# A change to a kernel

A Trainium2 kernel in raw Bass. Each change is traced through the code before it is run; then its result is given, and at the end why.

## The inputs

The reference program's inputs, by name, type and shape:

~~~text
L0_attn_x: float32 [4, 1024, 128]
L0_attn_qkv_w: float32 [128, 384]
L0_attn_qkv_b: float32 [384]
L0_attn_out_w: float32 [128, 128]
L0_attn_out_b: float32 [128]
L0_ffn_router_w: float32 [8, 128]
L0_ffn_rg: float32 [8, 128, 512]
L0_ffn_ru: float32 [8, 128, 512]
L0_ffn_rd: float32 [8, 512, 128]
L0_ffn_sg: float32 [128, 1024]
L0_ffn_su: float32 [128, 1024]
L0_ffn_sd: float32 [1024, 128]
L1_attn_ln_gamma: float32 [128]
L1_attn_ln_beta: float32 [128]
L1_attn_Wq: float32 [128, 128]
L1_attn_bq: float32 [128]
L1_attn_Wk: float32 [128, 128]
L1_attn_bk: float32 [128]
L1_attn_Wv: float32 [128, 128]
L1_attn_bv: float32 [128]
L1_attn_Wo: float32 [128, 128]
L1_attn_bo: float32 [128]
L1_attn_mu: float32 [1, 1, 1, 1]
L1_ffn_wqkv: float32 [2, 128, 1536]
L1_ffn_q_scale: float32 [2, 64]
L1_ffn_k_scale: float32 [2, 64]
L1_ffn_wo: float32 [2, 512, 128]
L1_ffn_ln_g: float32 [2, 128]
L1_ffn_ln_b: float32 [2, 128]
L1_ffn_w1: float32 [2, 128, 682]
L1_ffn_b1: float32 [2, 682]
L1_ffn_w2: float32 [2, 341, 128]
L1_ffn_b2: float32 [2, 128]
L2_attn_g: float32 [1]
L2_attn_uv_w: float32 [640, 128]
L2_attn_gamma: float32 [2, 128]
L2_attn_beta: float32 [2, 128]
L2_attn_w_rel: float32 [255]
L2_attn_o_w: float32 [128, 256]
L2_attn_res_scale: float32 [128]
L2_ffn_router_w: float32 [8, 128]
L2_ffn_wg: float32 [8, 128, 512]
L2_ffn_wu: float32 [8, 128, 512]
L2_ffn_wd: float32 [8, 512, 128]
L3_attn_Wq: float32 [128, 128]
L3_attn_Wk: float32 [128, 128]
L3_attn_Wv: float32 [128, 128]
L3_attn_Wb: float32 [16, 128]
L3_attn_Wo: float32 [128, 128]
L3_attn_conv_q: float32 [128, 4]
L3_attn_conv_k: float32 [128, 4]
L3_attn_conv_v: float32 [128, 4]
L3_attn_o_norm_w: float32 [8]
L3_ffn_W1: float32 [128, 512]
L3_ffn_b1: float32 [512]
L3_ffn_quantum_phases: float32 [512]
L3_ffn_quantum_weights_real: float32 [512]
L3_ffn_quantum_weights_imag: float32 [512]
L3_ffn_W2: float32 [512, 128]
L3_ffn_b2: float32 [128]
~~~

## The kernel

This version passes the check below. Parts that the changes do not touch are left out, as marked.

~~~python
from contextlib import ExitStack
import numpy as np
import concourse.bass as bass
from concourse import mybir
F32 = mybir.dt.float32
BF16 = mybir.dt.bfloat16
I32 = mybir.dt.int32
ALU = mybir.AluOpType
ACT = mybir.ActivationFunctionType
AX = mybir.AxisListType.X
NT = 4096
NC = 32
NB = 4
T = 1024
# ... lines 15 to 18 left out
class Signal:
    def __init__(self, sem):
        self.sem, self.n, self.at = sem, 0, {}
    def up(self, key=None, by=1):
        self.n += by
        self.at[key] = self.n
        return self.sem, by
class Rehearsal:
    def then_inc(self, sem, by):
        return self
# ... lines 29 to 33 left out
class Lane:
    def __init__(self, op, met, real):
        self.op, self.met, self.real = op, met, real
    def wait_ge(self, signal, key=LAST):
        if key is LAST:
            count = signal.n
        else:
            count = signal.at[key] if self.real else signal.at.get(key, 0)
        if self.met.get(signal, 0) < count:
            self.met[signal] = count
            if self.real:
                self.op.wait_ge(signal.sem, count)
# ... lines 46 to 48 left out
    def take(self, e, bank, key, *until):
        for signal, event in self.until.get(bank, ()):
            e.wait_ge(signal, event)
        self.until[bank] = until
        self.of[key] = bank
        return bank
# ... lines 55 to 61 left out
class Core:
# ... lines 63 to 75 left out
    def stage(self, pe=None, act=None, dve=None, pool=None, sp=None, keep=()):
        start = {s: s.n for s in self.signals.values()}
        for name, s in self.signals.items():
            if name not in keep:
                s.at = {}
# ... lines 81 to 108 left out
def program(nc, a, out):
    ctx = ExitStack()
    with ctx:
        core = Core(nc, ctx)
        sb, dram, stage, sig = core.sb, core.dram, core.stage, core.sig
        PS = ctx.enter_context(nc.psum_tensor("PS", [128, 8, 512], F32))
        PM, PV, SC = sig("pe_products"), sig("pe_weighted"), sig("pe_scores")
        AC, PW = sig("act_done"), sig("act_weights")
        DV, DG = sig("dve_done"), sig("dve_gated")
# ... lines 118 to 122 left out
        XT = sb([128, NT])
# ... lines 124 to 128 left out
        def take(e, bank, key, *until):
            return core.banks.take(e, bank, key, *until)
# ... lines 131 to 163 left out
        def turn_pe(e, src, tag, ring, wait, evac, n=NC):
# ... lines 165 to 216 left out
        def attention(first, wq, wk, wv, bq, bk, bvb, wo, extra, load, row, mix=None, also=None):
            with ExitStack() as c:
# ... lines 219 to 224 left out
                Qx = [sb([128, 4, T], BF16, c) for _ in range(2)]
                Kx = [sb([128, 4, T], BF16, c) for _ in range(2)]
# ... lines 227 to 235 left out
                if first:
# ... lines 237 to 241 left out
                    mD = dram([NP, 2, 2, T], BF16)
# ... lines 243 to 246 left out
                qD = dram([2, NB, 3, 128, T], BF16)
# ... lines 248 to 259 left out
                BB = (bq, bk)
# ... lines 261 to 352 left out
                def const_rows(e):
                    e.wait_ge(DV, "ones")
                    for u in range(2):
                        for lo in (KP, 64 + KP):
                            for x, (dst, src, n) in enumerate(
                                    ((Kx, consts[0], 2),) if first else
                                    ((Kx, consts[0], 1), (Kx, consts[1], 1), (Kx, consts[2], 1), (Qx, consts[3], 3))):
                                at = lo + x % 3
                                e.op.dma_start(dst[u][at:at + n, :, :].rearrange("p h (a n) -> p (h a) n", a=2),
# ... lines 362 to 370 left out
                def pe(e):
# ... lines 372 to 386 left out
                    def score(bk, p, kb, side, hf, rows=KS):
                        j, lo = p % 4, 64 * side
                        return e.op.matmul(PS[:, bk, :], Kx[p // 4 % 2][lo:lo + rows, j, kb * 128:kb * 128 + 128],
                                           Qx[p // 4 % 2][lo:lo + rows, j, hf * 512:hf * 512 + 512], start=True,
                                           stop=True)
                    for what, *i in order():
                        if what == "qk":
# ... lines 394 to 396 left out
                            e.op.matmul(PS[:, bm, :], W[qi][x], XT[:, b * T + hf * 512:b * T + hf * 512 + 512],
                                        start=True, stop=True).then_inc(*PM.up((what, *i)))
                        elif what == "v":
                            b, kq = i
                            bm = take(e, ring.next(), (what, *i), (DV, (what, *i)))
                            for k in range(4):
                                x0 = b * T + (4 * kq + k) * 128
                                t = e.op.matmul(PS[:, bm, 128 * k:128 * k + 128], XT[:, x0:x0 + 128], wv,
# ... lines 405 to 417 left out
                        elif what == "step":
# ... lines 419 to 428 left out
                            SC.at["unit", p // 4] = SC.n
                        elif what == "tile":
                            p, ps, blk, ti = i
                            u0, nu = TILES[ti]
                            bk = 3 * (n % 2)
                            n += 1
                            if fills(p, 4 * ps + blk, ti):
                                bm = take(e, ring.next(), ("fill", *i))
                                e.op.matmul(PS[:, bm, 0:384], ident[:], XT[:, 0:384], start=True, stop=True)
                            take(e, bk, (what, *i), (AC if ps else PW, (what, *i)))
# ... lines 439 to 441 left out
                            for x in range(nu):
                                y = u0 + x
                                t = score(bk + x, p, 2 * blk + y // 4, y % 2, y // 2 % 2,
                                          KG if gated(p, ps) else KS)
                            t.then_inc(*SC.up((what, *i)))
                            SC.at["unit", p // 4] = SC.n
# ... lines 448 to 488 left out
                def act(e):
# ... lines 490 to 495 left out
                    for what, *i in order():
# ... lines 497 to 520 left out
                        elif what == "tile":
                            p, ps, blk, ti = i
                            u0, nu = TILES[ti]
                            bk = 3 * (n % 2)
# ... lines 525 to 537 left out
                            if gated(p, ps):
                                t = e.op.activation(dst, PS[:, bk:bk + nu, :], ACT.Sigmoid, scale=S8)
                            else:
                                t = e.op.activation(dst, PS[:, bk:bk + nu, :], ACT.Exp, scale=S8)
# ... lines 542 to 548 left out
                def dve(e):
                    def then():
                        e.wait_ge(DV)
                        return e.op
# ... lines 553 to 573 left out
                    for what, *i in order():
                        if what == "qk":
# ... lines 576 to 578 left out
                            if b == 0:
# ... lines 580 to 588 left out
                                else:
                                    e.op.tensor_scalar(QS[qi][hf][:], src, bb, None, ALU.add).then_inc(
                                        *DV.up((what, *i)))
                                    DV.at["sum", qi, hf] = DV.n
                                continue
# ... lines 594 to 695 left out
                def pool(e):
                    def then():
                        e.wait_ge(PO)
                        return e.op
# ... lines 700 to 707 left out
                    for what, *i in order():
# ... lines 709 to 719 left out
                        elif what == "split":
                            b, qi, hf = i
                            pt = part[hf]
                            if b == 0:
# ... lines 724 to 727 left out
                                continue
# ... lines 729 to 743 left out
                def sp(e):
# ... lines 745 to 751 left out
                    for what, *i in order():
                        if what == "split":
                            b, qi, hf = i
                            if b == 0:
# ... lines 756 to 763 left out
                                continue
# ... lines 765 to 810 left out
        class Mixture:
# ... lines 812 to 858 left out
            def route_pe(self, e):
                e.wait_ge(RT, "route")
                for k in range(NC):
                    t = e.op.matmul(PS[:, 3, 8 * k:8 * k + 8], XT[:, 128 * k:128 * k + 128], self.rw[:], start=True,
# ... lines 863 to 909 left out
                def then():
                    e.wait_ge(DV)
                    return e.op
# ... lines 913 to 1071 left out
            def experts(self, also_pool=None, also_sp=None):
                ws, WE, slots, YE = self.ws, self.WE, self.slots, self.YE
                with ExitStack() as c:
# ... lines 1075 to 1141 left out
                    def act(e):
                        for what, x in order():
                            if what == "up":
                                for f in range(4):
# ... lines 1146 to 1149 left out
                                    e.op.activation(SG[n % 3][:], PS[:, b:b + 2, 0:320], ACT.Silu).then_inc(
# ... lines 1151 to 1176 left out
        def shared_expert(mix, sg, su, sd, load):
            nf = 8
            with ExitStack() as c:
# ... lines 1180 to 1193 left out
                def pe(e):
# ... lines 1195 to 1198 left out
                    for what, j, f in order():
                        if what == "up":
                            xs = XT[:, 512 * j:512 * j + 512]
# ... lines 1202 to 1219 left out
                def act(e):
                    mix.route_act(e)
                    for what, j, f in order():
                        if what == "up":
# ... lines 1224 to 1227 left out
                            e.op.activation(SG[i % 4][:], PS[:, bank(("g", j, f)), :], ACT.Silu).then_inc(
# ... lines 1229 to 1249 left out
        def norm_twice(gb, load):
            with ExitStack() as c:
# ... lines 1252 to 1267 left out
                def dve(e):
                    def then():
                        e.wait_ge(DV)
                        return e.op
# ... lines 1272 to 1290 left out
                    turn_dve_scaled(e, XT, "xa", gb[:, 0:1], gb[:, 1:2])
# ... lines 1292 to 1306 left out
        def local_layers(ahead):
            Y, HT = XN, XT
# ... lines 1309 to 1312 left out
            with ExitStack() as c0:
# ... lines 1314 to 1339 left out
                def masks(e):
                    e.wait_ge(BAND, "w")
                    e.op.copy(idb[:], ident[:]).then_inc(*AC.up())
                    for m in range(2):
                        for lo, at in ((0, (64, 0)), (64, (64, 128))):
                            for w in range(2):
                                e.op.copy(BB[lo:lo + 64, m, :, 64 * w:64 * w + 64],
                                          band[lo:lo + 64, m, at[w]:at[w] + 64].unsqueeze(1).broadcast_to([64, 4, 64])
# ... lines 1348 to 1361 left out
                def local_attention(l):
                    Y, HT = XN, XT
                    QKB, VB, SB = 0, 2, 3
                    MOVED = [sig(f"values_moved{i}") for i in range(3)]
                    with ExitStack() as c:
# ... lines 1367 to 1513 left out
                        def act(e):
# ... lines 1515 to 1521 left out
                            for what, n in rounds(("proj", 1), ("v", 1), ("root", 2), ("pT", 5), ("scores", 4), ("qkT", 3),
# ... lines 1523 to 1526 left out
                                elif what == "proj":
                                    pair = PS[:, QKB:QKB + 2, :].rearrange("p a n -> p (a n)")
# ... lines 1529 to 1531 left out
                                    e.op.copy(QK[i][:], pair).then_inc(*AC.up(("qk", n)))
# ... lines 1533 to 1568 left out
                        def dve(e):
                            def then():
                                e.wait_ge(DV)
                                return e.op
# ... lines 1573 to 1577 left out
                            for b in range(NB):
                                e.op.memset(HT[64:128, T * b:T * b + 1], 0.0).then_inc(*DV.up())
# ... lines 1580 to 1586 left out
                            for what, n in rounds(("cos", 1), ("scores", 4), ("lengths", 3), ("pT", 5), ("y", 6), ("add", 1),
# ... lines 1588 to 1597 left out
                                elif what == "cos":
                                    pair = PS[:, QKB:QKB + 2, :].rearrange("p k (h d) -> p k h d", h=8)
                                    e.wait_ge(AC, ("qk", n))
                                    e.op.tensor_tensor(pair, pair, TC[:, n % 8, :, :].unsqueeze(2).broadcast_to([128, 2, 8, 64]),
# ... lines 1602 to 1825 left out
        def layer_two():
            sc = 128.0 ** -0.5
            with ExitStack() as c:
# ... lines 1829 to 1831 left out
                rope = sb([128, 2, T], c=c)
# ... lines 1833 to 1837 left out
                QKT = [sb([128, 2, T], c=c) for _ in range(2)]
# ... lines 1839 to 1841 left out
                with ExitStack() as c1:
# ... lines 1843 to 1862 left out
                    def act(e):
# ... lines 1864 to 1870 left out
                        turn_act(e, XT, "xn")
# ... lines 1872 to 1877 left out
                    def dve(e):
                        def then():
                            e.wait_ge(DV)
                            return e.op
# ... lines 1882 to 1902 left out
                        turn_dve(e, XT, "xn")
                        turn_dve(e, XST, "xs")
                    stage(pe=pe, act=act, dve=dve, sp=sp)
                def unit(bs):
                    route = bs[0] == 0
                    last = bs[-1]
                    with ExitStack() as c1:
                        UT = sb([128, 2, T], c=c1)
                        V2 = sb([128, 8, 256], c=c1)
                        BT = [sb([128, T], c=c1) for _ in range(2)]
                        KR = [sb([128, T], c=c1) for _ in range(3)]
                        OU = sb([128, 2, T], c=c1)
                        tmp = [sb([128, 512], c=c1) for _ in range(2)]
                        TT = [sb([128, T], c=c1) for _ in range(2)]
# ... lines 1917 to 1983 left out
                        def pe(e):
# ... lines 1985 to 1989 left out
                            for what, b, jb in order():
                                t0 = b * T
                                if what == "count":
                                    next(steps, None)
                                elif what in ("base", "u"):
                                    for x, q in enumerate((0, 128) if what == "u" else (512, 640)):
                                        for hf in range(2):
                                            bk = take(e, ring.next(), (what, b, x, hf), (AC, (what, b, x, hf)))
                                            e.op.matmul(PS[:, bk, :], w[:, q:q + 128],
                                                        XST[:, t0 + 512 * hf:t0 + 512 * hf + 512], start=True,
                                                        stop=True).then_inc(*PM.up((what, b, x, hf)))
                                elif what == "v":
                                    for j in range(8):
                                        bk = take(e, ring.next(), ("v", b, j), (AC, ("v", b, j)))
                                        e.op.matmul(PS[:, bk, 0:256], XST[:, t0 + 128 * j:t0 + 128 * j + 128],
                                                    w[:, 256:512], start=True, stop=True).then_inc(*PM.up(("v", b, j)))
                                elif what == "score":
                                    e.wait_ge(DV, ("turned", b, 1))
                                    for hf in range(2):
                                        edge = jb < 2 and hf
                                        bk = take(e, ring.next(), ("s", b, jb, hf),
                                                  (DV, ("edge", b, jb)) if edge else (AC, ("s", b, jb, hf)))
                                        e.op.matmul(PS[:, bk, :], QKT[b % 2][:, 1, 128 * jb:128 * jb + 128],
# ... lines 2013 to 2025 left out
                                elif what == "out":
                                    for j in range(2):
                                        bk = take(e, ring.next(), ("out", b, j), (DV, ("x", b, j)))
                                        e.wait_ge(DV, ("o", b, 1))
                                        for q in range(4):
                                            cs = slice((4 * j + q) * 128, (4 * j + q + 1) * 128)
                                            for x in range(2):
                                                t = e.op.matmul(PS[:, bk, q * 128:(q + 1) * 128], OU[:, x, cs],
                                                                ow[:, x, :], start=x == 0, stop=x == 1)
                                        t.then_inc(*PM.up(("out", b, j)))
                        def act(e):
                            for what, b, jb in order():
                                if what in ("base", "u"):
# ... lines 2039 to 2043 left out
                                    for x in range(2):
                                        for hf in range(2):
                                            e.wait_ge(PM, (what, b, x, hf))
                                            e.op.activation(dst[x][:, 512 * hf:512 * hf + 512],
                                                            PS[:, bank((what, b, x, hf)), :], ACT.Silu).then_inc(
# ... lines 2049 to 2051 left out
                                elif what == "v":
                                    if b > bs[0]:
                                        e.wait_ge(PM, ("apply", b - 1, 7))
                                    for j in range(8):
                                        e.wait_ge(PM, ("v", b, j))
                                        e.op.activation(V2[:, j, :], PS[:, bank(("v", b, j)), 0:256], ACT.Silu
# ... lines 2058 to 2076 left out
                            def then():
                                e.wait_ge(DV)
                                return e.op
# ... lines 2080 to 2086 left out
                                elif what == "turned":
                                    i = jb
                                    e.wait_ge(AC, ("base", b, 1, 1))
                                    if b > bs[0] + 1:
                                        e.wait_ge(PM, ("s", b - 2, 7, 1))
                                    then().tensor_scalar(TT[0][:], BT[0][:], gam[:, 4 * i:4 * i + 1],
                                                         gam[:, 4 * i + 1:4 * i + 2], ALU.mult, ALU.add).then_inc(
                                        *DV.up())
                                    then().tensor_tensor(TT[0][:], TT[0][:], rope[:, 0, :], ALU.mult).then_inc(
                                        *DV.up())
                                    then().tensor_scalar(TT[1][:], BT[1][:], gam[:, 4 * i + 2:4 * i + 3],
                                                         gam[:, 4 * i + 3:4 * i + 4], ALU.mult, ALU.add).then_inc(
                                        *DV.up())
                                    then().tensor_tensor(TT[1][:], TT[1][:], rope[:, 1, :], ALU.mult).then_inc(
                                        *DV.up())
                                    then().tensor_tensor(QKT[b % 2][:, i, :], TT[0][:], TT[1][:], ALU.add).then_inc(
                                        *DV.up(("turned", b, i)))
                                elif what == "score" and jb < 2:
                                    e.wait_ge(PM, ("s", b, jb, 1))
                                    if b > bs[0]:
                                        e.wait_ge(AC, ("s", b - 1, jb, 1))
                                    e.op.tensor_tensor(tmp[jb][:], PS[:, bank(("s", b, jb, 1)), :], wr[:, jb, :],
                                                       ALU.add).then_inc(*DV.up(("edge", b, jb)))
                                elif what == "gate":
                                    e.wait_ge(PM, ("apply", b, 7))
                                    if b > bs[0]:
                                        e.wait_ge(PM, ("out", b - 1, 1))
                                    for x in range(2):
                                        e.op.tensor_tensor(OU[:, x, :],
                                                           PS[:, 4 + 2 * x:6 + 2 * x, :].rearrange("p a n -> p (a n)"),
                                                           UT[:, x, :], ALU.mult).then_inc(*DV.up(("o", b, x)))
                                elif what == "out":
                                    for j in range(2):
                                        e.wait_ge(PM, ("out", b, j))
                                        xo = X[:, 8 * b + 4 * j:8 * b + 4 * j + 4, :]
                                        then().tensor_tensor(xo, rows4(bank(("out", b, j))), xo, ALU.add).then_inc(
                                            *DV.up(("x", b, j)))
                                elif what == "row":
                                    mix.combine(e, RB, jb)
                                    row_stats(e, jb)
                            for _ in steps:
                                pass
                        stage(pe=pe, act=act, dve=dve, pool=pool, sp=sp, keep=("route_in",))
                def residual(e):
                    e.wait_ge(GC)
                    for j in range(NC // 4):
                        e.wait_ge(PO)
                        e.op.tensor_tensor(XR[:], chunk4(XN, j), bc3(res[:], 4), ALU.mult).then_inc(*PO.up())
                        e.wait_ge(PO)
                        e.op.tensor_tensor(chunk4(X, j), chunk4(X, j), XR[:], ALU.add).then_inc(*PO.up())
                unit([0, 1, 2])
                mix.experts(residual)
                unit([3])
        def delta_net(ffn):
            C = 4
            NG = T // C
            G = 8
            NGR = NG // G
            HALF = NG // 2
            with ExitStack() as c:
                KL = sb([128, 8, C, NG], c=c)
                QL = sb([128, 8, C, NG], c=c)
                WV = sb([128, 12, C, NG], c=c)
                RK, EQ, BL = [sb([128, T], c=c) for _ in range(3)]
                XNf = XN[:].rearrange("p c f -> p (c f)")
                def flat3(t):
                    return t[:].rearrange("p d c n -> p d (c n)")
                def halves(b, m):
                    return slice(64 * m + 16 * b, 64 * m + 16 * b + 16)
                wo = sb([128, 128], c=c)
                nw = sb([128, 1], c=c)
                CW, OW = sig("conv_in"), sig("output_in")
                with ExitStack() as c1:
                    cv = sb([128, 3, 4], c=c1)
                    wb = sb([128, 32], c=c1)
                    WC = sb([128, 3, 4, 128], c=c1)
                    BO = sb([128, 2, 32], c=c1)
                    SP = sb([128, 3, T], c=c1)
                    GN = sb([128, 6, NG], c=c1)
                    NBt = sb([128, C, NG], c=c1)
# ... lines 2167 to 2172 stand in the diff
                    TMK = XNf[:, 0:8 * NG].rearrange("p (d n) -> p d n", d=8)
                    TMV = NH.rearrange("p (d n) -> p d n", d=4)
                    work = [(k, b) for k in (1, 2, 0) for b in range(NB)]
                    FT = [sig(f"front_in{i}") for i in range(3)]
                    GI, BI, KI, QI = sig("gram_in"), sig("beta_in"), sig("k_root_in"), sig("q_square_in")
                    at = {1: 0, 2: 3, 3: 5}
                    def pair(b):
                        return PS[:, b:b + 2, :].rearrange("p a n -> p (a n)")
                    def load_delta(e):
                        e.op.dma_start(w, a["L3w"]).then_inc(*CW.up("w", 16))
                        e.op.dma_start(cv[:], a["L3c"]).then_inc(*CW.up("w", 16))
                        ffn.load(e)
                        for m in range(2):
                            e.op.dma_start(wo[64 * m:64 * m + 64], a["L3o"].rearrange(
                                "(x m d) f -> m x d f", m=2, d=4)[m]).then_inc(*OW.up("w", 16))
                            e.op.dma_start(nw[64 * m:64 * m + 64], a["L3_attn_o_norm_w"][4 * m:4 * m + 4].unsqueeze(
                                0).broadcast_to([16, 4]).unsqueeze(2)).then_inc(*OW.up("w", 16))
                    norm_stage(X, XN, 1e-5, "n3", XT, counted=True, also_sp=load_delta)
                    def sp(e):
                        for n, (k, b) in enumerate(work):
                            e.wait_ge(AC, ("silu", n))
                            for m in range(2):
                                if k < 2:
                                    t = e.op.dma_start(flat3((QL, KL)[k])[halves(b, m)], SP[:, n % 3, :])
                                else:
                                    t = e.op.dma_start(flat3(WV)[halves(b, m), 8:12], SP[64 * m:64 * m + 64, n % 3, :])
                                t.then_inc(*FT[n % 3].up(n, 16))
                            if n == 3:
                                e.wait_ge(AC, "gram")
                                for m in range(2):
                                    for bb in range(NB):
                                        for x in range(2):
                                            lo = 32 * bb + 16 * x
                                            e.op.dma_start(GN[halves(bb, m), 3 * x:3 * x + 3, :],
                                                           BG[lo:lo + 16, 0:3 * NG]).then_inc(*GI.up("gram", 16))
                                e.wait_ge(DV, "root")
                                for m in range(2):
                                    for bb in range(NB):
                                        e.op.dma_start(RK[halves(bb, m)], NH[32 * bb:32 * bb + 16]).then_inc(
                                            *KI.up("root", 16))
                        e.wait_ge(DV, "squares")
                        e.wait_ge(PO, "bias")
                        for m in range(2):
                            for bb in range(NB):
                                e.op.dma_start(EQ[halves(bb, m)], SQ[32 * bb:32 * bb + 16]).then_inc(
                                    *QI.up("squares", 16))
                    def pe(e):
                        e.wait_ge(DV, "diagonals")
                        e.wait_ge(AC, "diagonals")
                        for k in range(3):
                            e.op.matmul(PS[:, k, :], ones, DG[:, k].rearrange("p j f -> p (j f)"), start=True,
                                        stop=True).then_inc(*PM.up(("taps", k)))
                        def squares(n, src):
                            k, b = work[n]
                            e.wait_ge(AC, ("square", n))
                            for hf in range(2):
                                t = e.op.matmul(PS[32 * b:32 * b + 32, 4 + hf, :], BO[:, 0, :],
                                                src[:, 512 * hf:512 * hf + 512], start=True, stop=True)
                            t.then_inc(*PM.up(("n2", n)))
                        def gram():
                            e.wait_ge(DV, ("products", 3))
                            for x in range(2):
                                for lo, hi in ((0, 512), (512, 768)):
                                    for b in range(NB):
                                        y = 6 * NG * b + 768 * x
# ... lines 2238 to 2247 stand in the diff
                                    lo = 0 if hf else s
                                    x0 = T * b + 512 * hf - s
                                    t = e.op.matmul(PS[:, bk + hf, lo:512], WC[:, k, j, :], XT[:, x0 + lo:x0 + 512],
                                                    start=j == 3, stop=j == 0)
                            t.then_inc(*PM.up(("p", n)))
                            if n == 3:
                                for b2 in range(NB):
                                    squares(b2, XNf[:, T * b2:T * b2 + T])
                                gram()
                            if n == 4:
                                e.wait_ge(AC, "sqrt")
                                for hf in range(2):
                                    for bb in range(NB):
                                        t = e.op.matmul(PS[32 * bb:32 * bb + 32, 4 + hf, :], wb[:],
                                                        XT[:, T * bb + 512 * hf:T * bb + 512 * hf + 512], start=True,
                                                        stop=True)
                                t.then_inc(*PM.up("beta"))
                            if n == 9:
                                e.wait_ge(AC, "beta")
                            if n > 8:
                                squares(n - 1, SQ)
                        squares(11, SQ)
                    def act(e):
                        e.wait_ge(CW)
                        for k in range(3):
                            for j in (1, 3):
                                e.op.activation(DG[:, k, j, :], ident[:], ACT.Copy, scale=cv[:, k, j:j + 1]).then_inc(
# ... lines 2275 to 2283 stand in the diff
                                    e.wait_ge(DV, ("products", n - 3))
# ... lines 2285 to 2292 stand in the diff
                                    *AC.up(("square", n)))
                            elif k == 0:
                                if n == 8:
                                    e.wait_ge(BI, "beta")
                                else:
                                    e.wait_ge(PM, ("n2", n - 1))
                                e.wait_ge(AC, ("silu", n))
                                e.op.activation(SQ, SP[:, n % 3, :], ACT.Square).then_inc(*AC.up(("square", n)))
                            if n == 3:
                                e.wait_ge(PM, ("n2", 3))
                                e.op.activation(NH, pair(4), ACT.Sqrt).then_inc(*AC.up("sqrt"))
                                e.wait_ge(PM, "gram")
                                e.op.copy(BG[:, 0:3 * NG], PS[:, 6:8, :].rearrange("p a n -> p (a n)")[:, 0:3 * NG]
                                          ).then_inc(*AC.up("gram"))
                            if n == 4:
                                e.wait_ge(PM, "beta")
                                e.op.activation(SQ.rearrange("p (c n) -> p c n", c=C),
                                                pair(4).rearrange("p (n c) -> p c n", c=C), ACT.Sigmoid).then_inc(
                                    *AC.up("beta"))
                                e.wait_ge(AC, "beta")
                                for m in range(2):
                                    for bb in range(NB):
                                        e.op.dma_start(BL[halves(bb, m)], SQ[32 * bb:32 * bb + 16]).then_inc(
                                            *BI.up("beta", 16))
                    def dve(e):
                        def then():
                            e.wait_ge(DV)
                            return e.op
                        e.op.memset(BO[:], 0.0).then_inc(*DV.up())
                        e.op.memset(ones, 1.0).then_inc(*DV.up())
                        e.wait_ge(DV)
                        for x in range(2):
                            e.op.tensor_reduce(BO[:, x, 16 * x:16 * x + 16], ident[:].rearrange("p (h d) -> p h d", d=8),
                                               AX, ALU.add).then_inc(*DV.up())
                        e.op.memset(wb[:], 0.0).then_inc(*DV.up())
                        e.wait_ge(CW)
                        for k in range(3):
                            for j in (0, 2):
                                e.op.tensor_scalar(DG[:, k, j, :], ident[:], cv[:, k, j:j + 1], None, ALU.mult
                                                   ).then_inc(*DV.up("diagonals"))
                        then().tensor_copy(wb[:, 0:16], w[:, 512:528]).then_inc(*DV.up())
                        for k in (1, 2, 0):
                            e.wait_ge(PM, ("taps", k))
                            wk = w[:, 128 * k:128 * k + 128]
                            rows = PS[:, k, :].rearrange("p (j f) -> p j f", j=4)
# ... lines 2338 to 2343 stand in the diff
                                           (rows, wk.unsqueeze(1).broadcast_to([128, 4, 128]))]
# ... lines 2345 to 2352 stand in the diff
                                lo = 6 * NG * b + NG * at[o]
                                e.op.tensor_tensor(PR[:, lo:lo + NG * (C - o)], k[:, NG * o:T], k[:, 0:NG * (C - o)],
                                                   ALU.mult).then_inc(*DV.up(("products", b)))
                        e.wait_ge(AC, "sqrt")
                        e.op.tensor_scalar(NH, NH, 1e-6, None, ALU.max).then_inc(*DV.up())
                        then().reciprocal(NH, NH).then_inc(*DV.up("root"))
                        rk = RK[:].rearrange("p (c n) -> p c n", c=C)
                        bl = BL[:].rearrange("p (c n) -> p c n", c=C)
                        e.wait_ge(KI, "root")
                        e.wait_ge(BI, "beta")
                        then().tensor_tensor(bl, bl, rk, ALU.mult).then_inc(*DV.up())
                        then().scalar_tensor_tensor(out=NBt[:], in0=bl, scalar=-1.0, in1=rk, op0=ALU.mult,
                                                    op1=ALU.mult).then_inc(*DV.up())
                        e.wait_ge(GI, "gram")
                        e.wait_ge(DV)
                        for o in (1, 2, 3):
                            gn = GN[:, at[o]:at[o] + C - o, :]
                            e.op.tensor_tensor(gn, gn, NBt[:, o:C, :], ALU.mult).then_inc(*DV.up())
                        for i in range(3):
                            e.wait_ge(FT[i], (3, 1, 2)[i])
                        e.op.tensor_tensor(WV[:, 0:8].rearrange("p d c n -> p d (c n)"), flat3(KL),
                                           NBt[:].rearrange("p c n -> p (c n)").unsqueeze(1).broadcast_to([128, 8, T]),
                                           ALU.mult).then_inc(*DV.up())
                        def solve(lo, hi, tm):
                            for j in range(C - 1):
                                for i in range(j + 1, C):
                                    g = GN[:, at[i - j] + j, :].unsqueeze(1).broadcast_to([128, hi - lo, NG])
                                    then().tensor_tensor(tm, WV[:, lo:hi, j, :], g, ALU.mult).then_inc(*DV.up())
                                    then().tensor_tensor(WV[:, lo:hi, i, :], WV[:, lo:hi, i, :], tm, ALU.add
                                                         ).then_inc(*DV.up())
                        solve(0, 8, TMK)
                        for i in range(3):
                            e.wait_ge(FT[i], (6, 7, 5)[i])
                        e.op.tensor_tensor(WV[:, 8:12].rearrange("p d c n -> p d (c n)"),
                                           WV[:, 8:12].rearrange("p d c n -> p d (c n)"),
                                           BL[:].unsqueeze(1).broadcast_to([128, 4, T]), ALU.mult).then_inc(*DV.up())
                        solve(8, 12, TMV)
                        e.wait_ge(PM, ("n2", 11))
                        then().tensor_scalar(SQ, pair(4), 1e-12, 8e-6, ALU.max, ALU.mult).then_inc(*DV.up("squares"))
                        for i in range(3):
                            e.wait_ge(FT[i], 9 + i)
                    stage(pe=pe, act=act, dve=dve, pool=ffn.bias_pool, sp=sp)
                PP = sb([128, 128], c=c)
                KS = [BL[:, 256 * i:256 * i + 256].rearrange("p (n d c) -> p n d c", n=G, d=8) for i in range(2)]
                NS = [BL[:, 512 + 256 * i:768 + 256 * i].rearrange("p (n c d) -> p n c d", n=G, c=C) for i in range(2)]
                UP = [sb([128, G, 4, C, 9], c=c) for _ in range(2)]
                SO = [sb([128, 4, C, G], c=c) for _ in range(2)]
                ON = sb([128, 4, T // 2], c=c)
                OF = sb([128, NB, T // 2], c=c)
                RS = RK[:].rearrange("p (c n) -> p c n", c=C)
                SHs = [XNf[:, i * G * 160:(i + 1) * G * 160] for i in range(2)]
                TO = XNf[:, 2 * G * 160:2 * G * 160 + G * 128]
                OIN = [sig(f"delta_in{i}") for i in range(3)]
                STORE = sig("stored")
                MAGIC, TURN, FW = ffn.MAGIC, ffn.TURN, ffn.FW
                w1, w2, b1, A, wb = ffn.w1, ffn.w2, ffn.b1, ffn.A, ffn.wb
                RT, ST = sb([128, 512], c=c), XNf[:, 2 * G * 160 + G * 128:NT]
                DC, DA = ring_s, stats[:].rearrange("p c s -> p (c s)")[:, 0:128]
                wbs, MG = sb([128, 4], c=c), sb([128, 2], c=c)
                HID, REST = 6, 7
                NEAR = 1 - 2e-6
                def hidden_rows(j, k):
                    if j < 5:
                        t = (ON[:].rearrange("p m n -> p (m n)"), OF[:].rearrange("p m n -> p (m n)"))[j % 2]
                        return t[:, 512 * k:512 * k + 512].rearrange("p (q n) -> p q n", q=4)
                    return KL[:, 4 * (j % 2) + k, :, 0:128]
                def down_bank(j):
                    return 5 if j < 4 else 4 if j < 7 else 0
                ss = [PS[:, 4 + h, :].rearrange("p (c n) -> p c n", c=C) for h in range(2)]
                def state(n):
                    x = n % 8
                    return PS[:, x // 2, 160 * (x % 2):160 * (x % 2) + 160].rearrange("p (m d c) -> p m d c", m=4, d=8)
                PIECES = ((0, HALF), (HALF, HALF + 96), (HALF + 96, NG))
                when = {19: [("mean", 0, 0)], 20: [("root", 0, 0)], 21: [("out", 0, 0)], 30: [("mean", 1, 0)],
                        31: [("root", 1, 0), ("out", 1, 0)]}
                for b, g in enumerate((22, 23, 25, 26)):
                    when.setdefault(g, []).append(("proj", 0, b))
                    when.setdefault(g + 1, []).append(("add", 0, b))
                for j in range(7):
                    when.setdefault(4 * j + 4, []).append(("down", 0, j))
# ... lines 2433 to 2462 left out
                def pe(e):
                    e.wait_ge(DV, "pairs")
                    e.wait_ge(FW)
                    def product(i, b, stop):
                        j, k = i // 4, i % 4
                        return e.op.matmul(PS[:, b, :], w1[:, 128 * k:128 * k + 128], XT[:, 512 * j:512 * j + 512],
# ... lines 2469 to 2501 left out
                    def proj(x, b):
                        n = (PIECES[x][1] - PIECES[x][0]) * C // 128
                        if x < 2:
                            bk = take(e, 6 + b % 2 if x else 4, ("proj", x, b), (DV, ("x", x, b)))
                            at_ = 0
                        else:
                            bk, at_ = 4, 128 * b
# ... lines 2509 to 2512 left out
                        for q in range(n):
                            lo = tokens(x).start + 128 * q
                            t = e.op.matmul(PS[:, bk, at_ + q * 128:at_ + (q + 1) * 128], OF[:, b, lo:lo + 128], wo[:],
# ... lines 2516 to 2623 left out
                def dve(e):
                    def then():
                        e.wait_ge(DV)
                        return e.op
# ... lines 2628 to 2667 left out
                    for n in range(NG):
# ... lines 2669 to 2700 left out
                        if n + 1 < NG:
# ... lines 2702 to 2721 left out
                    def then():
                        e.wait_ge(PO)
                        return e.op
# ... lines 2725 to 2770 left out
                def then():
                    e.wait_ge(DV)
                    return e.op
# ... lines 2774 to 2793 left out
        with ExitStack() as c:
            w = sb([128, 640], c=c)
            bqk = sb([128, 4], c=c)
            cs_ = sb([128, 2, T], c=c)
# ... lines 2798 to 2800 left out
            with ExitStack() as c1:
# ... lines 2802 to 2812 left out
                norm_stage(X, XN, 1e-5, "n0", XT, load_x, pool=mix.zero_pool)
# ... lines 2814 to 2857 left out
def _constants():
# ... lines 2859 to 2868 left out
    co, si = _np.cos(ang).astype(f).T, _np.sin(ang).astype(f).T
# ... lines 2870 to 2890 left out
    c["tok"] = _np.ascontiguousarray(_np.arange(4096, dtype=f).reshape(32, 128).T)
    fr = f(10000.0) ** (_np.arange(64, dtype=f) / f(64))
    ang = (t[:, None] * fr[None, :]).astype(f).astype(_np.float64)
    co, si = _np.cos(ang).astype(f).T, _np.sin(ang).astype(f).T
    c["rope2"] = _np.stack([_np.concatenate([co, co]), _np.concatenate([-si, si])])
    return c
def _layouts(a):
# ... lines 2898 to 2903 left out
    bq, bk = b[0:128], b[128:256]
    d["L0b"] = _np.stack([bq, bq[sw], bk, bk[sw]], axis=1)
    d["L1w"] = _np.stack([a["L1_attn_W" + x].T for x in "qkvo"])
    d["L1p"] = _np.stack([a["L1_attn_ln_gamma"], a["L1_attn_ln_beta"], a["L1_attn_bq"], a["L1_attn_bk"],
                          _np.broadcast_to(a["L1_attn_mu"].reshape(1), (128,)), a["L1_attn_bq"]], axis=1)
    d["L0r"] = a["L0_ffn_router_w"].T
    d["L2r"] = a["L2_ffn_router_w"].T
    w = a["L2_attn_uv_w"].T
    h64 = _np.arange(128) ^ 64
    d["L2w"] = _np.concatenate([w, w[:, 512:640][:, h64]], axis=1)
    d["L2o"] = a["L2_attn_o_w"].T.reshape(2, 128, 128).transpose(1, 0, 2)
# ... lines 2915 to 2919 left out
    d["L3w"] = _np.concatenate([a["L3_attn_W" + x].T for x in "qkv"] + [a["L3_attn_Wo"].T, a["L3_attn_Wb"].T], axis=1)
    d["L3o"] = a["L3_attn_Wo"].T
# ... lines 2922 to 2941 left out
~~~

## The check

Each version is built for the chip and then run in the instruction-level simulator with its race detector on. The run must end, and the outputs must be finite and agree with the reference within bounds. A version can fail by a data race, a semaphore race, a deadlock, NaN or inf, wrong values, a read of memory that it has not written, or a refusal by the build. The simulator fills memory that was never written with NaN and refuses most reads of bytes that still belong to an earlier tile.

## Change 1, to the kernel above

~~~diff
--- before.py
+++ after.py
@@ -2167,6 +2167,7 @@
                     BG, NH, SQ = XNf[:, 0:3 * NG], XNf[:, 2 * T:3 * T], XNf[:, 3 * T:4 * T]
                     ffn.b2 = EQ[:, 0:128]
                     PR = QL[:].rearrange("p d c n -> p (d c n)")
+                    CB = [PR[:, 4 * 6 * NG + T * i:4 * 6 * NG + T * i + T] for i in range(2)]
                     w = SP[:, 2, 0:528]
                     DG = GN[:].rearrange("p a n -> p (a n)").rearrange("p (k j f) -> p k j f", k=3, j=4)
                     ones = NBt[:, 0, 0:128]
@@ -2238,10 +2239,21 @@
                                         t = e.op.matmul(PS[32 * b:32 * b + 32, 6 + lo // 512, 0:hi - lo], BO[:, x, :],
                                                         PR[:, y + lo:y + hi], start=x == 0, stop=x == 1)
                             t.then_inc(*PM.up("gram"))
-                        e.wait_ge(DV, "taps")
                         for n, (k, b) in enumerate(work):
                             bk = 2 * (n % 2)
+                            if n in (0, 2):
+                                bk = take(e, 4, ("p", n), (DV, ("conv", n)))
+                                if n == 0:
+                                    e.wait_ge(DV, ("taps", 1))
+                                for hf in range(2):
+                                    x0 = T * b + 512 * hf
+                                    t = e.op.matmul(PS[:, bk + hf, :], w[:, 128 * k:128 * k + 128], XT[:, x0:x0 + 512],
+                                                    start=True, stop=True)
+                                t.then_inc(*PM.up(("p", n)))
+                                continue
                             take(e, bk, ("p", n), (AC, ("silu", n)))
+                            if n == 1:
+                                e.wait_ge(DV, "taps")
                             for j in (3, 2, 1, 0):
                                 s = 3 - j
                                 for hf in range(2):
@@ -2275,9 +2287,13 @@
                                     *AC.up("diagonals"))
                         ffn.theta_act(e)
                         for n, (k, b) in enumerate(work):
-                            e.wait_ge(PM, ("p", n))
+                            if n in (0, 2):
+                                e.wait_ge(DV, ("conv", n))
+                            else:
+                                e.wait_ge(PM, ("p", n))
                             if n == 2:
                                 e.wait_ge(DV, "taps")
+                                e.wait_ge(PM, ("p", 2))
                             if n > 2:
                                 e.wait_ge(FT[n % 3], n - 3)
                                 if work[n - 3][0] == 1:
@@ -2285,8 +2301,8 @@
                                 if work[n - 3][0] < 2:
                                     e.wait_ge(AC, ("square", n - 3))
                             e.op.activation(SP[:, n % 3, :].rearrange("p (c n) -> p c n", c=C),
-                                            pair(2 * (n % 2)).rearrange("p (n c) -> p c n", c=C), ACT.Silu).then_inc(
-                                *AC.up(("silu", n)))
+                                            (CB[n // 2] if n in (0, 2) else pair(2 * (n % 2))).rearrange(
+                                                "p (n c) -> p c n", c=C), ACT.Silu).then_inc(*AC.up(("silu", n)))
                             if k == 1:
                                 e.wait_ge(AC, ("silu", n))
                                 e.op.activation(XNf[:, T * b:T * b + T], SP[:, n % 3, :], ACT.Square).then_inc(
@@ -2338,6 +2354,7 @@
                             if k < 2:
                                 e.op.tensor_tensor(WC[:, k], rows, wk.unsqueeze(1).broadcast_to([128, 4, 128]),
                                                    ALU.mult).then_inc(*DV.up("taps"))
+                                DV.at["taps", k] = DV.n
                                 continue
                             for m in range(2):
                                 by_head = [t.rearrange("p j (x m d) -> p j m x d", m=2, d=4)[:, :, m] for t in
@@ -2345,8 +2362,19 @@
                                 e.op.tensor_tensor(
                                     WC[:, 2, :, 64 * m:64 * m + 64].rearrange("p j (x d) -> p j x d", d=4), by_head[0],
                                     by_head[1], ALU.mult).then_inc(*DV.up("taps"))
+                        def conv(n):
+                            y, raw = CB[n // 2], pair(4)
+                            e.wait_ge(PM, ("p", n))
+                            e.op.tensor_scalar(y, raw, cv[:, 1, 3:4], None, ALU.mult).then_inc(*DV.up())
+                            for s in (1, 2, 3):
+                                then().scalar_tensor_tensor(
+                                    out=y[:, s:T], in0=raw[:, 0:T - s], scalar=cv[:, 1, 3 - s:4 - s], in1=y[:, s:T],
+                                    op0=ALU.mult, op1=ALU.add).then_inc(*DV.up(("conv", n)))
+                        conv(0)
                         ffn.theta_dve(e)
                         for b in range(NB):
+                            if b == 1:
+                                conv(2)
                             k = SP[:, b % 3, :]
                             e.wait_ge(AC, ("silu", b))
                             for o in (1, 2, 3):
~~~

### Trace

1. The hunks, in the diff's order.
 - Setup: `CB` names two T-wide slices of `PR`, which is the storage of `QL`.
 - `pe`: the `"taps"` wait leaves the loop's head. For n = 0 and 2 a raw product goes to banks 4 and 5 under `take(e, 4, ...)`, after `("taps", 1)` for n = 0. The `"taps"` wait returns at n = 1.
 - `act`, waits: n = 0 and 2 wait on `("conv", n)` instead of `("p", n)`; n = 2 also waits on `("p", 2)`.
 - `act`, source: Silu reads `CB[n // 2]` for n = 0 and 2.
 - `dve`, taps: a new key `("taps", k)` on `DV`.
 - `dve`, conv: `conv(n)` reads `pair(4)` and writes `CB`. `conv(0)` runs before `theta_dve`, and `conv(2)` in the product loop at b = 1.

2. Does `CB` fit? NG = 1024 / 4 = 256, so `PR` has 8·4·256 = 8192 elements. Products for b = 0..3 end at 4·6·256 = 6144. `CB[0]` is 6144 to 7168 and `CB[1]` is 7168 to 8192, inside the tile and clear of the products. `QL` is written later by the SP queue for k = 0, that is n = 8 to 11, after `e.wait_ge(AC, ("silu", n))`; that count includes silu 0 and silu 2. No new memory is taken.

3. Is the arithmetic the same convolution? `work` starts (1,0), (1,1), (1,2), (1,3), so n = 0 and 2 are k = 1 with b = 0 and 2. The old path uses tap j = 3 - s shifted by s, with columns from s. The new one multiplies raw by `cv[:, 1, 3:4]` and adds `raw[:, 0:T - s]` times `cv[:, 1, 3 - s:4 - s]` into `y[:, s:T]`. For s = 3 that is tap 0, shifted by 3, as before. `w[:, 128:256]` matches `wk` for k = 1.

4. Are the operands legal? `scalar_tensor_tensor` takes one PSUM tensor (`raw`), one SBUF tensor (`y`) and a [P, 1] SBUF scalar. The Trainium skill's PSUM page allows a VectorE instruction at most one tensor input from PSUM, which holds. The output is fp32 in SBUF. Each matmul writes 512 fp32 columns, one bank. The in-place `y[:, s:T]` is the same range in and out, and every update goes through `then()`, which waits for the previous one.

5. Is `w` overwritten too early? `w = SP[:, 2, 0:528]`, and silu 2 writes `SP[:, 2, :]`. ACT waits at n = 2 for `"taps"` and `("p", 2)`. The wb copy from `w[:, 512:528]` precedes the taps increments on DVE, and each following increment is later in the count. The raw product for n = 2 increments `("p", 2)`. All printed readers are covered.

6. Is there a cycle? DVE finishes taps after the three tap matmuls, then `conv(0)` waits for p0. PE issues p0 after `("taps", 1)`, then p1 after all taps, then p2 after conv 0. ACT does silu 0 after conv 0 and silu 1 after p1. DVE does products 0 after silu 0, then `conv(2)` after p2, and ACT does silu 2 after conv 2. Every wait points at something earlier; no cycle shows in these lines.

7. Banks 0 to 3 with the late `"taps"` wait. Tap products sit in banks 0, 1 and 2. The raw product at n = 0 writes only banks 4 and 5. n = 1 writes banks 2 and 3 after `"taps"`. n = 4 is now the first to take bank 0, and PE has already met `"taps"`, so the tap rows are read by then.

8. Banks 4 and 5 between the raw products. n = 0 takes bank 4 with `(DV, ("conv", 0))` as its release. n = 2 takes bank 4 and waits for that event, so both readers of the first raw product are finished. The release now recorded is `(DV, ("conv", 2))`.

9. Who next writes banks 4 and 5? At n = 3, after the matmuls into banks 2 and 3, PE runs `squares(b2, ...)` for b2 = 0..3. It writes `PS[32 * b:32 * b + 32, 4 + hf, :]` without calling `take`. Its only wait is `e.wait_ge(AC, ("square", n))`. The question is whether any wait met by PE implies that `conv(2)` has finished reading `pair(4)`.

10. PE's waits from n = 2 on, in order: DV conv 0 at n = 2; at n = 3 `take(e, 2, ...)`, which waits for `(AC, ("silu", 1))`; then AC square 0 for `squares(0)`. ACT counts go silu 0, square 0, silu 1, square 1, silu 2, square 2. silu 2 is the first ACT step that waits for conv 2. square 0 lies below silu 1, so that wait is already met and adds nothing. square 1 for `squares(1)` also precedes silu 2. Only `squares(2)` waits for square 2 and thereby for conv 2.

11. So `squares(0)` writes partitions 0 to 31 of banks 4 and 5, and `squares(1)` partitions 32 to 63, while nothing orders them after `conv(2)`. `conv(2)` reads all 128 partitions of both banks, four times, on DVE. It stands behind `theta_dve`, the wait for silu 0 and products 0. PE needs conv 0, silu 1 and the n = 3 matmuls; none of these depends on `conv(2)`. PE's own queue orders raw product 2 before `squares(0)`, but does not cover the DVE reader.

12. Could another line close it? The `DV` wait in `gram()`, on `("products", 3)`, comes after all four `squares`. The `"sqrt"` wait comes at n = 4. The recorded release `(DV, ("conv", 2))` is consumed only by a later `take` of bank 4, and `squares` makes none. `ffn.theta_dve` and `theta_act` are left out, but neither runs on PE, and square 0 and square 1 are issued on ACT before the conv 2 wait.

13. A later access: ACT's Sqrt on `pair(4)` waits for n2 of 3, which follows square 3 and so conv 2; it is ordered. The new `("taps", 1)` key is set before its reader needs it.

14. Weighing: layout, arithmetic, operands and wait graph hold. The fault is the unordered PE write in `squares(0)` and `squares(1)` against DVE's reads in `conv(2)`, in the same bank and quadrant, which the Trainium skill's PSUM page calls a collision hazard. It could also spoil values for the first 64 partitions, but the race detector should meet the missing order first. The forecast is a data race on PSUM banks 4 and 5.

Verdict before the run: it fails with a data race (chance of passing: 5 in 100).

### Result

The version failed with a data race.

~~~text
PsumBankConflict: PSUM bank conflict (core 0): PE WRITE(PS) and the earlier DVE READ(PS) both use PSUM bank 4, partitions 0-31, and nothing orders them: the earlier instruction is DVE instruction #3322 and engine PE is only synchronized with DVE instructions through #3314.
Prior Instruction I-34142 : DVE TensorScalarPtr wait:S[pe_products]>=1958 out=[dt.float32@t349_set+7168:[[8192, 128], [1, 1024]]] in=[dt.float32@PS_set+2048:[[4096, 128], [1, 1024]], dt.float32@t356_set+7:[[12, 128], [1, 1]]] op0=AluOpType.mult reverse0=False op1=AluOpType.bypass reverse1=False apply_transpose=False is_tensor_scalar_addr=False is_scalar_tensor_tensor=False is_tensor_tensor_scan=False negate_second_output=False  update:S[dve_done]++1
Current Instruction I-33876 :  PE Matmult out=[dt.float32@PS_set+2048:[[4096, 32], [1, 512]]] in=[dt.float32@t3_set:[[4096, 128], [1, 512]], dt.float32@t359_set:[[64, 128], [1, 32]]] start_tensor_calc=True stop_tensor_calc=True tile_size=(128, 32) tile_position=(0, 0) 
~~~

## Trying a fix

Steps 9 to 11 found this. The PE write to bank 4, partitions 0-31, is `squares(0)`; DVE #3322 reads `PS_set+2048` into `t349_set+7168`, `CB[1]`, so it is `conv(2)`'s first instruction. PE knows DVE only through #3314. PE must wait for `("conv", 2)` before `squares(0)`.

~~~diff
--- before.py
+++ after.py
@@ -2264,4 +2264,5 @@
                             t.then_inc(*PM.up(("p", n)))
                             if n == 3:
+                                e.wait_ge(DV, ("conv", 2))
                                 for b2 in range(NB):
                                     squares(b2, XNf[:, T * b2:T * b2 + T])
~~~

The key ends on the last of the four `conv(2)` instructions, so all reads of banks 4 and 5 precede every `squares` write. No cycle should arise: `conv(2)` needs the raw product already issued and silu 0, and `squares(2)` already depended on it through square 2. No memory or increment is added. The remaining risk is a second fault hidden later, perhaps in left-out lines or in the values, but the traced arithmetic and storage hold. Chance of passing: 91 in 100.

The patched version passed the check.

The pass confirms that the added wait removes the reported conflict and that no cycle or value fault lay behind it in the simulator; the patched version was not run on a chip. The patch cures the fault: the wait precedes all four `squares` calls of n = 3 and follows the last read of `conv(2)`. It gives up the overlap of `squares(0)` and `squares(1)` with `conv(2)`, and keeps every line of the change.

## Why change 1 failed

The Trainium skill's PSUM page decides the case: two engines on one bank and quadrant must be ordered. The hardware does not arbitrate and colliding reads return wrong data, so results on a chip could be wrong whenever the accesses overlap; a write landing between reads would also replace raw values (not run). Before the change the printed convolution used banks 0 to 3 and no `conv` read banks 4 and 5.

The trace in hindsight. The forecast was right, by the real cause. Steps 9 to 11 decided it.

Step 8 is false where it says "both readers of the first raw product are finished". `conv(0)` reads it in four instructions, one `tensor_scalar` and three `scalar_tensor_tensor`; the recorded event is the last of them, so the release still covers all.

The pass of the patched version supports, in the simulator, the closings on layout, operands, arithmetic and the wait graph. The `squares(1)` part of the finding is not in the message, but the same added wait precedes it. Step 12 leaves the contents of `theta_dve` and `theta_act` unseen.

To carry over. When a change puts a new reader on PSUM banks, list every access by another engine to the same banks and quadrants, reads as well as writes, including those that bypass the bank bookkeeping. Check that waits order each of them against the new reader; for a later access, some wait met by its engine must imply the new reader's last instruction.
